# A change to a kernel

A Trainium2 kernel in raw Bass. Each change is traced through the code before it is run; then its result is given, and at the end why.

## The inputs

The reference program's inputs, by name, type and shape:

~~~text
x: float32 [64, 128, 256]
adj: int32 [64, 128, 128]
L0_gnn_ln1_g: float32 [256]
L0_gnn_ln1_b: float32 [256]
L0_gnn_ln2_g: float32 [256]
L0_gnn_ln2_b: float32 [256]
L0_gnn_wq: float32 [256, 256]
L0_gnn_bq: float32 [256]
L0_gnn_wk: float32 [256, 256]
L0_gnn_bk: float32 [256]
L0_gnn_wv: float32 [256, 256]
L0_gnn_bv: float32 [256]
L0_gnn_wo: float32 [256, 256]
L0_gnn_bo: float32 [256]
L0_gnn_w1: float32 [256, 1024]
L0_gnn_b1: float32 [1024]
L0_gnn_w2: float32 [1024, 256]
L0_gnn_b2: float32 [256]
L1_gnn_Wq: float32 [256, 256]
L1_gnn_Wk: float32 [256, 256]
L1_gnn_Wv: float32 [256, 256]
L1_gnn_Wo: float32 [256, 256]
L1_gnn_bo: float32 [256]
L1_gnn_gamma: float32 [256]
L1_gnn_beta: float32 [256]
~~~

## The kernel

This version passes the check below. Parts that the changes do not touch are left out, as marked.

~~~python
import concourse.bass as bass
from concourse import mybir
from contextlib import ExitStack
GRAPHS, NODES, D = 64, 128, 256
HEADS = 8
HD = D // HEADS
HIDDEN = 4 * D
PER = 4
GROUPS = GRAPHS // PER + 1
TOK = PER * NODES
KT = D // 128
HT = HIDDEN // 128
# ... lines 13 to 18 left out
ALL = slice(None)
def size(g):
    return 2 if isinstance(g, int) and g in (0, GROUPS - 1) else PER
def pairs(g):
    return range(size(g) // 2)
def graph0(g):
    return 0 if isinstance(g, int) and g == 0 else PER * g - 2
def pair0(g):
    return 0 if isinstance(g, int) and g == 0 else 2 * g - 1
def ln0(g):
# ... lines 29 to 34 stand in the diff
    return slice(2 * q, 2 * q + 2)
def build(nc, x, adj, ln1_g, ln1_b, ln2_g, ln2_b, wq, bq, wk, bk, wv, bv, wo, bo, w1, b1, w2, b2,
          wq1, wk1, wv1, wo1, bo1, gamma, beta, out):
    f32, f32r, i32 = mybir.dt.float32, mybir.dt.float32r, mybir.dt.int32
    ALU, ACT = mybir.AluOpType, mybir.ActivationFunctionType
    def group_of(t, inner, g):
        if isinstance(g, int) and g == 0:
            return t[0:2].rearrange(f"b {inner} -> n b {inner[-1]}")
        if isinstance(g, int) and g == GROUPS - 1:
            return t[GRAPHS - 2:GRAPHS].rearrange(f"b {inner} -> n b {inner[-1]}")
        return t[2:GRAPHS - 2].rearrange(f"(g b) {inner} -> g n b {inner[-1]}", b=PER)[g - 1]
    with ExitStack() as ctx:
        def sb(name, shape, dt=f32):
            return ctx.enter_context(nc.sbuf_tensor(name, shape, dt))
        def sem(name):
            return ctx.enter_context(nc.semaphore(name))
# ... lines 51 to 54 left out
        w1_p = parts("w1", [128, KT, HIDDEN])
        w2_p = parts("w2", [128, HT, D])
        qk1_p = parts("qk1", [128, KT, D])
        vo1_p = parts("vo1", [128, KT, D])
# ... lines 59 to 66 left out
        rows = {n: sb(n + "_r", [128, D]) for n in ("bo", "b2", "bo1", "gamma", "beta")}
        ident = sb("ident", [128, 128])
        minus_half = sb("minus_half", [128, PER])
        probe = sb("probe", [128, 1])
        xs = sb("xs", [128, PER, D])
# ... lines 72 to 75 left out
        adj_s = sb("adj_s", [128, PER, NODES])
        bias0 = sb("bias0", [128, PER, NODES])
        pen1 = sb("pen1", [128, PER, NODES])
        x_bo = sb("x_bo", [128, PER, D])
        nx = sb("nx", [128, PER, D])
        nxT = parts("nxT", [128, KT, TOK])
        qT = sb("qT", [128, KT, TOK])
        kT = sb("kT", [128, KT, TOK])
# ... lines 84 to 90 left out
        x1 = sb("x1", [128, PER, D])
        x1_b2 = sb("x1_b2", [128, PER, D])
        n2T = parts("n2T", [128, KT, TOK])
        hT = parts("hT", [128, HT, TOK])
        x2 = sb("x2", [128, PER, D])
        x2T_f = sb("x2T_f", [128, KT, TOK])
        x2T = parts("x2T", [128, KT, TOK])
        tT = sb("tT", [128, KT, TOK])
        vo = sb("vo", [128, PER, D])
        p1 = sb("p1", [128, PER, NODES])
        p1T = sb("p1T", [128, PER, NODES])
        neg_max1 = sb("neg_max1", [128, PER])
# ... lines 103 to 108 stand in the diff
            return flat(t).rearrange("p (t n) -> p t n", t=KT)
        raw = {"wk": x1[:, 0:KT, :], "wq": x1[:, KT:2 * KT, :], "wv": square(pen1[:, :, :]),
               "wq1": x2[:, 0:KT, :], "wk1": x2[:, KT:2 * KT, :],
               "wv1": square(p1[:, :, :]), "wo1": square(p1T[:, :, :])}
        w1_raw = (flat(x2T_f[:, :, :]), flat(tT[:, :, :]))
        w2_raw = (y[:, :, :], vo[:, :, :])
# ... lines 115 to 121 stand in the diff
        down_bank = (4, 5)
# ... lines 123 to 128 stand in the diff
        adj_load = sem("adj_load")
        out_store = sem("out_store")
# ... lines 131 to 142 left out
        pe_t, pe_vo = sem("pe_t"), sem("pe_vo")
# ... lines 144 to 147 left out
        act_n2T = sem("act_n2T")
        act_h, act_h_hi = sem("act_h"), sem("act_h_hi")
        act_x2T, act_x2T_hi = sem("act_x2T"), sem("act_x2T_hi")
        act_t, act_vo = sem("act_t"), sem("act_vo")
        act_p1, act_p1T = sem("act_p1"), sem("act_p1T")
        ln_dve = {n: sem(f"ln{n}_dve") for n in (1, 2, 3)}
# ... lines 154 to 156 left out
        dve_n2T = sem("dve_n2T")
        dve_h = sem("dve_h")
        dve_x2 = sem("dve_x2")
        dve_x2T = sem("dve_x2T")
        dve_t, dve_vo = sem("dve_t"), sem("dve_vo")
        dve_s1, dve_r1 = sem("dve_s1"), sem("dve_r1")
        dve_y = sem("dve_y")
        dve_out = sem("dve_out")
        ln_pool = {n: sem(f"ln{n}_pool") for n in (1, 2, 3)}
        pool_adj, pool_pen0, pool_edge = sem("pool_adj"), sem("pool_pen0"), sem("pool_edge")
        pool_bias = sem("pool_bias")
        pool_pen1, pool_adj_f = sem("pool_pen1"), sem("pool_adj_f")
        pool_xbo, pool_x1b, pool_x2b = sem("pool_xbo"), sem("pool_x1b"), sem("pool_x2b")
        pool_out = sem("pool_out")
        row_loads = [(rows["bo"], bo), (rows["b2"], b2), (rows["bo1"], bo1), (rows["gamma"], gamma),
                     (rows["beta"], beta)]
        VECS_ALL, ROWS_ALL, L1_ALL = 16 * len(vectors), 16 * len(row_loads), 16 * 4
        block = ctx.enter_context(nc.Block())
        @block.sync
        def _(sp):
            def load_x(g):
                sp.wait_ge(ln_dve[1], ln0(g))
# ... lines 179 to 199 left out
            for t in range(KT):
                sp.dma_start(w1_raw[t], w1[128 * t:128 * t + 128]).then_inc(w_load["w1"], 16)
# ... lines 202 to 209 left out
            with sp.Fori(4, GROUPS - 1) as g:
                load_adj(g)
                load_x(g)
# ... lines 213 to 223 stand in the diff
            mm, tr = nc.tensor.matmul, nc.tensor.transpose
            def mm3(out, a, b, first=True, last=True):
                (a_hi, a_lo), (b_hi, b_lo) = a, b
                mm(out, a_hi, b_hi, start=first, stop=False)
                mm(out, a_hi, b_lo, start=False, stop=False)
                return mm(out, a_lo, b_hi, start=False, stop=last)
            def both(p, *index):
                return [part[index] for part in p]
            def nodes(b):
                return slice(128 * b, 128 * b + 128)
            def row(b):
                return slice(D * (b % 2), D * (b % 2) + D)
# ... lines 236 to 297 left out
            def project_q(g, m, B=False):
                if m == 0:
                    pe.wait_ge(act_k, 2 * g + 1)
                elif B:
                    pe.wait_ge(dve_t, g - 1)
                for t in range(KT):
                    last = mm3(bank[q_bank[m]][:, toks(g)], both(wq_p, ALL, t, nodes(m)), both(nxT, ALL, t, toks(g)),
                               t == 0, t == KT - 1)
                last.then_inc(pe_q, 1)
# ... lines 307 to 326 left out
            def p_transpose(g, q):
                for r in range(HPT):
                    pe.wait_ge(dve_p, 4 * (pair0(g) + q) + r + 1)
                    for place in range(4):
                        last = tr(bank[r][:, nodes(place)], p_s[:, r, place, :], ident[:, :])
                    last.then_inc(pe_pT, 1)
            def attend(g, q):
                pe.wait_ge(act_pT, 2 * (pair0(g) + q) + 2)
                pe.wait_ge(dve_pT, 2 * (pair0(g) + q) + 2)
                pe.wait_ge(act_v, pair0(g) + q + 1)
                for place in range(4):
                    b, t = 2 * q + place // 2, place % 2
                    for r in range(HPT):
                        last = mm(bank[av_bank][HD * r:HD * r + HD, nodes(place)], v[:, b, HPT * t + r, :],
                                  pT[:, r, place, :], start=True, stop=True, tile_position=(0, HD * r))
                last.then_inc(pe_av, 1)
            def out_project(g, q):
                pe.wait_ge(dve_attn, pair0(g) + q + 1)
                for b in range(2):
                    for t in range(KT):
                        last = mm(bank[wo_bank][:, row(b)], avT[:, 2 * b + t, :], wo_f[:, t, :],
                                  start=(t == 0), stop=(t == KT - 1))
                last.then_inc(pe_wo, 1)
            def n2_transpose(g, P, B):
                if P:
                    pe.wait_ge(act_k, 2 * g + 4)
                if B:
                    pe.wait_ge(act_t, g)
# ... lines 355 to 365 stand in the diff
                elif j == 2:
                    pe.wait_ge(dve_y, graph0(g) - 2 if not isinstance(g, int) or g > 1 else graph0(g))
                elif j == 3:
                    pe.wait_ge(dve_y, graph0(g))
# ... lines 370 to 376 stand in the diff
                if q == 0:
                    pe.wait_ge(dve_h, HT * g + 5)
                for b in (2 * q, 2 * q + 1):
# ... lines 380 to 399 stand in the diff
                if P:
                    pe.wait_ge(act_q, 2 * g + 5)
                pe.wait_ge(act_t, g + 1)
# ... lines 403 to 409 stand in the diff
                if A:
# ... lines 411 to 423 stand in the diff
                pe.wait_ge(act_vo, g + 1)
                if size(g) > 2:
# ... lines 426 to 432 stand in the diff
                A2 = A and size(ga) > 2
                if B:
                    if isinstance(gb, int) and gb == 0:
# ... lines 436 to 485 left out
                    project_k(gp, 1)
                if B:
# ... lines 488 to 497 stand in the diff
                    scores(gp, 0)
                if B:
                    for q in pairs(gb):
                        vo_project(gb, q, A)
                    p1_transpose(gb)
                if P and size(gp) > 2:
                    if B:
                        pe.wait_ge(dve_s1, gb + 1)
# ... lines 506 to 511 stand in the diff
            shift_v()
            pe.wait_ge(dve_nxT, 2)
# ... lines 514 to 524 left out
            turn(1, 0, None)
            turn(2, 1, 0)
            turn(3, 2, 1)
# ... lines 528 to 535 stand in the diff
            for n, src, k in vectors:
                act.dma_start(vec_rows[first_col[n]:first_col[n] + k, :], src.rearrange("(t p) -> t p", p=128)).then_inc(vec_load, 16)
            def identity(dst, src, **kw):
                return run(dst, src, ACT.Identity, **kw)
# ... lines 540 to 554 left out
            def layer1_high(k):
                w, scale = ((qk1_p, SCALE1), (vo1_p, 1.0))[k]
                act.wait_ge(pe_l1_mm, 1 + k)
                run(w[0][:, :, :], bank[7 - k][:, :].rearrange("p (m d) -> p m d", m=KT), ACT.Copy,
                    scale=scale).then_inc(act_hi, 1)
# ... lines 560 to 568 left out
            def q_copy(g, t):
                act.wait_ge(pe_q, 2 * g + t + 1)
                run(qT[:, t, toks(g)], bank[q_bank[t]][:, toks(g)], ACT.Identity, bias=cols["bq"][:, t:t + 1]).then_inc(act_q, 1)
            def v_copy(g, q):
                act.wait_ge(pe_v, pair0(g) + q + 1)
                act.wait_ge(pe_av, pair0(g) - 1 if q == 0 and not (isinstance(g, int) and g < 2) else pair0(g))
                identity(v[:, of_pair(q), :, :],
                         bank[v_bank[q]][:, :].rearrange("p (b h d) -> p b h d", b=2, h=HEADS)).then_inc(act_v, 1)
            def exps(g, q, r):
                act.wait_ge(dve_s, 4 * (pair0(g) + q) + r + 1)
                for place in range(4):
                    last = run(bank[r][:, NODES * place:NODES * place + NODES], p_s[:, r, place, :], ACT.Exp, scale=-1.0,
                               bias=neg_max[:, r, place:place + 1], accum_out=psum[:, r, place:place + 1])
                last.then_inc(act_p, 1)
            def pT_copy(g, q, r):
                act.wait_ge(pe_pT, 4 * (pair0(g) + q) + r + 1)
                run(pT[:, r, :, :], bank[r][:, :].rearrange("p (h n) -> p h n", h=4), ACT.Identity).then_inc(act_pT, 1)
# ... lines 586 to 595 stand in the diff
                identity(hT[0][:, j, toks(g)], h).then_inc(act_h_hi, 1)
# ... lines 597 to 622 stand in the diff
                A2 = A and size(ga) > 2
                if B:
                    run(probe[:, :], minus_half[:, 0:1], ACT.Gelu)
# ... lines 626 to 654 left out
                    k_copy(gp, 1)
                if B:
# ... lines 657 to 666 stand in the diff
                    exps1(gb)
                if P:
# ... lines 669 to 672 left out
                if P:
                    exps(gp, 0, 1)
                    if size(gp) > 2:
# ... lines 676 to 681 stand in the diff
            high("wk", wk_p, cols["ln1_g"])
            act.wait_ge(dve_shift, 1)
# ... lines 684 to 694 left out
            turn(1, 0, None)
            turn(2, 1, 0)
            turn(3, 2, 1)
# ... lines 698 to 705 stand in the diff
            V.memset(minus_half[:, :], -0.5).then_inc(dve_half, 1)
            def low(dst, src, hi, gain=None):
                if gain is None:
                    return V.tensor_tensor(dst, src, hi.bitcast(f32), ALU.subtract)
                return V.scalar_tensor_tensor(out=dst, in0=src, scalar=gain, in1=hi.bitcast(f32),
                                              op0=ALU.mult, op1=ALU.subtract)
            def shifts_kq():
                dve.wait_ge(pe_shift, 1)
                V.tensor_tensor(cols["bk"], bank[2][:, 0:KT], cols["bk"], ALU.add).then_inc(dve_shift, 1)
                V.tensor_tensor(cols["bq"], bank[2][:, KT:2 * KT], cols["bq"], ALU.add).then_inc(dve_shift, 1)
                dve.wait_ge(dve_shift, 3)
                V.tensor_scalar(cols["bq"], cols["bq"], SCALE0, None, ALU.mult).then_inc(dve_shift, 1)
# ... lines 718 to 745 left out
            def l1_copy(i, n):
                dve.wait_ge(pe_l1, 1 + i)
                V.tensor_copy(l1_T[n], bank[6 + i % 2][:, :].rearrange("p (c d) -> p c d", c=KT)).then_inc(dve_l1, 1)
            def l1_low(k, n, w, scale):
# ... lines 750 to 760 stand in the diff
                    V.bn_aggr(t["mv"][:, b, :], t["stats"][:, b, :]).then_inc(s, 1)
                dve.wait_ge(s, ln0(g) + 2 * k)
# ... lines 763 to 769 stand in the diff
                    V.tensor_scalar(dst[:, b, :], src[:, b, :], t["mv"][:, b, 0:1], t["rstd"][:, b:b + 1],
# ... lines 771 to 777 stand in the diff
                normed(1, g, xs, nx)
            def nxT_low(g):
                for t in range(KT):
                    dve.wait_ge(act_nxT, 2 * g + t + 1)
                    low(nxT[1][:, t, toks(g)], bank[nx_bank[t]][:, toks(g)], nxT[0][:, t, toks(g)]).then_inc(dve_nxT, 1)
            def biased(g, q, r):
                dve.wait_ge(pe_s, pair0(g) + q + 1)
# ... lines 785 to 792 left out
            def divided(g, q, r):
                count = 4 * (pair0(g) + q) + r + 1
# ... lines 795 to 799 left out
            def pT_copy(g, q, r):
                dve.wait_ge(pe_pT, 4 * (pair0(g) + q) + r + 1)
                V.tensor_copy(pT[:, r, :, :], bank[r][:, :].rearrange("p (h n) -> p h n", h=4)).then_inc(dve_pT, 1)
            def attn_copy(g, q):
                dve.wait_ge(pe_av, pair0(g) + q + 1)
                V.tensor_copy(avT[:, :, :], bank[av_bank][:, :].rearrange("p (h n) -> p h n", h=4)).then_inc(dve_attn, 1)
            def residual1(g, q, B):
                dve.wait_ge(pe_wo, pair0(g) + q + 1)
                if q == 0:
                    dve.wait_ge(pool_xbo, g + 1)
                    if B:
                        dve.wait_ge(pool_x1b, g)
                V.tensor_tensor(x1[:, of_pair(q), :], bank[wo_bank][:, :].rearrange("p (b d) -> p b d", b=2),
                                x_bo[:, of_pair(q), :], ALU.add).then_inc(dve_x1, 1)
# ... lines 814 to 854 stand in the diff
            def residual3(g, q):
# ... lines 856 to 879 stand in the diff
                if C:
                    sums3(gc)
# ... lines 882 to 891 left out
                if C:
                    moments(3, gc)
                if B:
# ... lines 895 to 907 stand in the diff
                if C:
                    norm3(gc)
# ... lines 910 to 948 left out
                if A2:
# ... lines 950 to 952 left out
                    residual1(ga, 1, B)
                if B:
                    x2T_low(gb)
# ... lines 956 to 965 stand in the diff
                    biased1(gb)
                if P:
# ... lines 968 to 981 left out
                if P:
                    divided(gp, 0, 1)
                    divided(gp, 0, 2)
# ... lines 985 to 990 stand in the diff
            moments(1, 0)
            dve.wait_ge(dve_cols, 1)
            V.tensor_scalar(ln1_gs[:, :], cols["ln1_g"], SCALE0, None, ALU.mult).then_inc(dve_shift, 1)
# ... lines 994 to 1004 left out
            turn(1, 0, None, None)
            turn(2, 1, 0, None)
            turn(3, 2, 1, 0)
# ... lines 1008 to 1019 stand in the diff
            P.memset(ident[:, :], 0.0).then_inc(pool_ident, 1)
            pool.wait_ge(pool_ident, 1)
            P.affine_select(out=ident[:, :], in_=ident[:, :], compare_op=ALU.not_equal, fill=1.0, base=0,
                            pattern=[[-1, 128]], channel_multiplier=1).then_inc(pool_ident, 1)
            def row_of(n, k):
                return rows[n][:, None, :].to_broadcast([128, k, D])
# ... lines 1026 to 1032 stand in the diff
                pool.wait_ge(pool_adj_f, g)
                pool.sem_inc(stand_pool, 1)
# ... lines 1035 to 1037 left out
                P.tensor_scalar(pen0[:, 0:k, :], adj_g[:, 0:k, :], 0.0, MASKED, ALU.is_le, ALU.mult).then_inc(pool_pen0, 1)
# ... lines 1039 to 1046 left out
            def bias(g):
# ... lines 1048 to 1052 left out
            def mask1(g):
                k = size(g)
                pool.wait_ge(dve_s1, g)
                pool.wait_ge(pool_adj_f, g + 1)
                pool.sem_inc(stand_pool, 1)
                P.tensor_scalar(pen1[:, 0:k, :], adj_f[:, 0:k, :], 0.0, MASKED, ALU.is_equal, ALU.mult).then_inc(pool_pen1, 1)
# ... lines 1059 to 1064 left out
            def first_x_plus_bo():
                pool.wait_ge(x_bo_load, 16)
                pool.wait_ge(dve_shift, 7)
                P.tensor_tensor(x_bo[:, 0:2, :], x_bo[:, 0:2, :], row_of("bo", 2), ALU.add).then_inc(pool_xbo, 1)
            def x_plus_bo(g):
                k = size(g)
                pool.wait_ge(x_load, 16 * g + 16)
                pool.wait_ge(dve_x1, pair0(g))
                P.tensor_tensor(x_bo[:, 0:k, :], xs[:, 0:k, :], row_of("bo", k), ALU.add).then_inc(pool_xbo, 1)
            def x1_plus_b2(g):
                k = size(g)
                pool.wait_ge(dve_x1, pair0(g) + k // 2)
                pool.wait_ge(dve_x2, pair0(g))
                P.tensor_tensor(x1_b2[:, 0:k, :], x1[:, 0:k, :], row_of("b2", k), ALU.add).then_inc(pool_x1b, 1)
# ... lines 1079 to 1091 stand in the diff
                    first_x_plus_bo()
                if C:
                    rstd(3, gc)
                if P:
                    rstd(1, gp)
                    pool.wait_ge(ln_dve[1], ln_end(gp))
                if not B:
                    rstd(2, ga)
                    pool.wait_ge(ln_dve[2], ln_end(ga))
# ... lines 1101 to 1109 left out
                if A and B:
                    rstd(2, ga)
                    pool.wait_ge(ln_dve[2], ln_end(ga))
                if P:
                    x_plus_bo(gp)
                if A:
                    x1_plus_b2(ga)
# ... lines 1117 to 1122 stand in the diff
            bias(0)
            move_up(0)
            turn(1, 0, None, None)
            turn(2, 1, 0, None)
            turn(3, 2, 1, 0)
# ... lines 1128 to 1138 stand in the diff
        'L1_gnn_gamma', 'L1_gnn_beta']
def kernel(**inputs):
# ... lines 1141 to 1154 left out
~~~

## The check

Each version is built for the chip and then run in the instruction-level simulator with its race detector on. The run must end, and the outputs must be finite and agree with the reference within bounds. A version can fail by a data race, a semaphore race, a deadlock, NaN or inf, wrong values, a read of memory that it has not written, or a refusal by the build. The simulator fills memory that was never written with NaN and refuses most reads of bytes that still belong to an earlier tile.

## Change 1, to the kernel above

~~~diff
--- before.py
+++ after.py
@@ -29,6 +29,8 @@
     return 0 if isinstance(g, int) and g == 0 else 13 * g - 6
 def ln_end(g):
     return ln0(g) + 3 * size(g) + 1
+def is_last(g):
+    return isinstance(g, int) and g == GROUPS - 1
 def toks(g):
     return slice(0, NODES * size(g))
 def of_pair(q):
@@ -103,6 +105,11 @@
         sum1 = sb("sum1", [128, PER])
         rsum1 = sb("rsum1", [128, PER])
         y = sb("y", [128, PER, D])
+        own = {"x2": xs[:, 0:2, :], "y": xs[:, 2:4, :], "x2T_f": qT, "x2T": nxT, "tT": kT, "vo": x_bo,
+               "p1": adj_s, "p1T": bias0}
+        usual = {"x2": x2, "y": y, "x2T_f": x2T_f, "x2T": x2T, "tT": tT, "vo": vo, "p1": p1, "p1T": p1T}
+        def home(n, g):
+            return (own if is_last(g) else usual)[n]
         def flat(t):
             return t.rearrange("p t n -> p (t n)")
         def square(t):
@@ -115,7 +122,9 @@
         l1_T = {"wq1": x1_b2[:, 0:KT, :], "wk1": x1_b2[:, KT:2 * KT, :], "wv1": x1[:, 0:KT, :]}
         bv_cols = x1[:, KT, :].rearrange("p (t n) -> p t n", t=KT)
         lns = {n: dict(stats=sb(f"stats{n}", [128, PER, 6]), mv=sb(f"mv{n}", [128, PER, 2]),
-                       ve=sb(f"ve{n}", [128, PER]), rstd=sb(f"rstd{n}", [128, PER])) for n in (1, 2, 3)}
+                       ve=sb(f"ve{n}", [128, PER]), rstd=sb(f"rstd{n}", [128, PER])) for n in (1, 2, 3, 4)}
+        def ln_of(n, g):
+            return lns[4 if n == 3 and is_last(g) else n]
         bank = [ctx.enter_context(nc.psum_tensor(f"bank{i}", [128, 512], f32)) for i in range(8)]
         av_bank, wo_bank = 0, 1
         up_bank = (4, 5, 6, 7)
@@ -123,6 +132,11 @@
         nx_bank, k_bank, q_bank, v_bank = (6, 7), (5, 6), (5, 4), (6, 5)
         x2_bank, t_bank, s1_bank, vo_bank = (7, 4), (7, 4), 5, (6, 7)
         p1_bank, av1_bank, n2_bank = 4, (6, 7), (6, 7)
+        usual_banks = dict(up=up_bank, down=down_bank, n2=n2_bank, x2=x2_bank, t=t_bank, s1=s1_bank, vo=vo_bank,
+                           p1=p1_bank, av1=av1_bank)
+        own_banks = dict(up=(0, 1, 2, 3), down=(0,), n2=(2, 3), x2=(2, 3), t=(2, 3), s1=1, vo=(0,), p1=3, av1=(2,))
+        def at(n, g):
+            return (own_banks if is_last(g) else usual_banks)[n]
         w_load = {n: sem(f"{n}_load") for n in ("wk", "wq", "wv", "wo", "w1", "w2", "l1")}
         vec_load, row_load = sem("vec_load"), sem("row_load")
         x_load, x_bo_load = sem("x_load"), sem("x_bo_load")
@@ -213,11 +227,13 @@
                 store(g - 3)
             load_adj(GROUPS - 1)
             load_x(GROUPS - 1)
-            for g in range(GROUPS - 4, GROUPS - 1):
+            for g in range(GROUPS - 4, GROUPS - 2):
                 store(g)
-            for b, finished, count in ((0, pool_out, 2 * GROUPS), (1, dve_out, 2)):
-                sp.wait_ge(finished, count)
-                sp.dma_start(out[GRAPHS - 2 + b], y[:, b, :]).then_inc(out_store, 16)
+            sp.wait_ge(dve_out, PER)
+            sp.dma_start(group_of(out, "n d", GROUPS - 2), y[:, :, :]).then_inc(out_store, 16)
+            for b in range(2):
+                sp.wait_ge(dve_out, PER + b + 1)
+                sp.dma_start(out[GRAPHS - 2 + b], home("y", GROUPS - 1)[:, b, :]).then_inc(out_store, 16)
             sp.wait_ge(out_store, 16 * (GROUPS + 1))
         @block.tensor
         def _(pe):
@@ -355,11 +371,15 @@
                 pe.wait_ge(ln_dve[2], ln_end(g))
                 for t in range(KT):
                     for b in range(size(g)):
-                        last = tr(bank[n2_bank[t]][:, nodes(b)], nx[:, b, 128 * t:128 * t + 128], ident[:, :])
+                        last = tr(bank[at("n2", g)[t]][:, nodes(b)], nx[:, b, 128 * t:128 * t + 128], ident[:, :])
                     last.then_inc(pe_n2T, 1)
             def mlp_up(g, j, A):
                 if j == 0:
                     pe.wait_ge(dve_n2T, 2 * g + 2)
+                if is_last(g):
+                    if j >= 4:
+                        pe.wait_ge(dve_h, HT * g + j - 3)
+                elif j == 0:
                     pe.wait_ge(act_p1T, g)
                 elif j == 1 and A:
                     pe.wait_ge(act_v, pair0(g + 1) + size(g + 1) // 2)
@@ -370,7 +390,7 @@
                 elif j >= 4:
                     pe.wait_ge(dve_h, HT * g + j - 3)
                 for t in range(KT):
-                    last = mm3(bank[up_bank[j % 4]][:, toks(g)], both(w1_p, ALL, t, nodes(j)), both(n2T, ALL, t, toks(g)),
+                    last = mm3(bank[at("up", g)[j % 4]][:, toks(g)], both(w1_p, ALL, t, nodes(j)), both(n2T, ALL, t, toks(g)),
                                t == 0, t == KT - 1)
                 last.then_inc(pe_up, 1)
             def mlp_down(g, q):
@@ -380,20 +400,21 @@
                     for j in range(HT):
                         if b == 0:
                             pe.wait_ge(dve_h, HT * g + j + 1)
-                        last = mm3(bank[down_bank[q]][:, row(b)], both(hT, ALL, j, nodes(b)), both(w2_p, ALL, j),
+                        last = mm3(bank[at("down", g)[q]][:, row(b)], both(hT, ALL, j, nodes(b)), both(w2_p, ALL, j),
                                    j == 0, j == HT - 1)
                 last.then_inc(pe_down, 1)
             def x2_transpose(g):
                 pe.wait_ge(dve_x2, pair0(g) + size(g) // 2)
                 for t in range(KT):
                     for b in range(size(g)):
-                        last = tr(bank[x2_bank[t]][:, nodes(b)], x2[:, b, 128 * t:128 * t + 128], ident[:, :])
+                        last = tr(bank[at("x2", g)[t]][:, nodes(b)], home("x2", g)[:, b, 128 * t:128 * t + 128], ident[:, :])
                     last.then_inc(pe_x2T, 1)
             def t_project(g):
                 pe.wait_ge(dve_x2T, 2 * g + 2)
                 for m in range(KT):
                     for t in range(KT):
-                        last = mm3(bank[t_bank[m]][:, toks(g)], both(qk1_p, ALL, t, nodes(m)), both(x2T, ALL, t, toks(g)),
+                        last = mm3(bank[at("t", g)[m]][:, toks(g)], both(qk1_p, ALL, t, nodes(m)),
+                                   both(home("x2T", g), ALL, t, toks(g)),
                                    t == 0, t == KT - 1)
                     last.then_inc(pe_t, 1)
             def scores1(g, P):
@@ -403,7 +424,7 @@
                 pe.wait_ge(dve_t, g + 1)
                 for b in range(size(g)):
                     for t in range(KT):
-                        last = mm(bank[s1_bank][:, nodes(b)], tT[:, t, nodes(b)], x2T_f[:, t, nodes(b)],
+                        last = mm(bank[at("s1", g)][:, nodes(b)], home("tT", g)[:, t, nodes(b)], home("x2T_f", g)[:, t, nodes(b)],
                                   start=(t == 0), stop=(t == KT - 1))
                 last.then_inc(pe_s1, 1)
             def vo_project(g, q, A):
@@ -411,13 +432,13 @@
                     pe.wait_ge(dve_n2T, 2 * g + 3 + q)
                 for b in (2 * q, 2 * q + 1):
                     for t in range(KT):
-                        last = mm3(bank[vo_bank[q]][:, row(b)], both(x2T, ALL, t, nodes(b)), both(vo1_p, ALL, t),
+                        last = mm3(bank[at("vo", g)[q]][:, row(b)], both(home("x2T", g), ALL, t, nodes(b)), both(vo1_p, ALL, t),
                                    t == 0, t == KT - 1)
                 last.then_inc(pe_vo, 1)
             def p1_transpose(g):
                 pe.wait_ge(act_p1, graph0(g) + size(g))
                 for b in range(size(g)):
-                    last = tr(bank[p1_bank][:, nodes(b)], p1[:, b, :], ident[:, :])
+                    last = tr(bank[at("p1", g)][:, nodes(b)], home("p1", g)[:, b, :], ident[:, :])
                 last.then_inc(pe_p1T, 1)
             def attend1(g):
                 pe.wait_ge(act_p1T, g + 1)
@@ -426,7 +447,7 @@
                     pe.wait_ge(dve_vo, g)
                 for q in pairs(g):
                     for b in (2 * q, 2 * q + 1):
-                        last = mm(bank[av1_bank[q]][:, row(b)], p1T[:, b, :], vo[:, b, :], start=True, stop=True)
+                        last = mm(bank[at("av1", g)[q]][:, row(b)], home("p1T", g)[:, b, :], home("vo", g)[:, b, :], start=True, stop=True)
                     last.then_inc(pe_av1, 1)
             def turn(gp, ga, gb):
                 P, A, B = gp is not None, ga is not None, gb is not None
@@ -488,10 +509,9 @@
                     t_project(gb)
                 if P:
                     project_q(gp, 0)
+                    project_q(gp, 1, B)
                 if A:
                     n2_transpose(ga, P, B)
-                if P:
-                    project_q(gp, 1, B)
                 if B:
                     scores1(gb, P)
                 if P:
@@ -506,6 +526,39 @@
                     project_v(gp, 1)
                 if B:
                     attend1(gb)
+            def last_turn(ga, gb):
+                for j in range(4):
+                    mlp_up(gb, j, True)
+                p_transpose(ga, 0)
+                mlp_up(gb, 4, True)
+                attend(ga, 0)
+                mlp_up(gb, 5, True)
+                out_project(ga, 0)
+                mlp_up(gb, 6, True)
+                mlp_up(gb, 7, True)
+                mlp_down(gb, 0)
+                n2_transpose(ga, False, False)
+                mlp_down(gb, 1)
+                for j in range(4):
+                    mlp_up(ga, j, False)
+                x2_transpose(gb)
+                mlp_up(ga, 4, False)
+                mlp_up(ga, 5, False)
+                t_project(gb)
+                mlp_up(ga, 6, False)
+                mlp_up(ga, 7, False)
+                scores1(gb, False)
+                vo_project(gb, 0, False)
+                mlp_down(ga, 0)
+                p1_transpose(gb)
+                x2_transpose(ga)
+                vo_project(gb, 1, False)
+                t_project(ga)
+                attend1(gb)
+                scores1(ga, False)
+                vo_project(ga, 0, False)
+                p1_transpose(ga)
+                attend1(ga)
             vector_columns()
             shifts_kq()
             norm_transpose(0)
@@ -528,8 +581,7 @@
             with pe.Fori(3, GROUPS - 2) as g:
                 turn(g + 1, g, g - 1)
             turn(GROUPS - 1, GROUPS - 2, GROUPS - 3)
-            turn(None, GROUPS - 1, GROUPS - 2)
-            turn(None, None, GROUPS - 1)
+            last_turn(GROUPS - 1, GROUPS - 2)
         @block.scalar
         def _(act):
             run = nc.scalar.activation
@@ -586,10 +638,10 @@
             def n2T_copy(g):
                 for t in range(KT):
                     act.wait_ge(pe_n2T, 2 * g + t + 1)
-                    identity(n2T[0][:, t, toks(g)], bank[n2_bank[t]][:, toks(g)]).then_inc(act_n2T, 1)
+                    identity(n2T[0][:, t, toks(g)], bank[at("n2", g)[t]][:, toks(g)]).then_inc(act_n2T, 1)
             def gelu(g, j):
                 act.wait_ge(pe_up, HT * g + j + 1)
-                h = bank[up_bank[j % 4]][:, toks(g)]
+                h = bank[at("up", g)[j % 4]][:, toks(g)]
                 run(h, h, ACT.Gelu, bias=cols["b1"][:, j:j + 1]).then_inc(act_h, 1)
                 act.wait_ge(act_h, HT * g + j + 1)
                 act.wait_ge(pe_down, pair0(g))
@@ -597,26 +649,27 @@
             def x2T_copy(g):
                 for t in range(KT):
                     act.wait_ge(pe_x2T, 2 * g + t + 1)
-                    identity(x2T_f[:, t, toks(g)], bank[x2_bank[t]][:, toks(g)]).then_inc(act_x2T, 1)
+                    identity(home("x2T_f", g)[:, t, toks(g)], bank[at("x2", g)[t]][:, toks(g)]).then_inc(act_x2T, 1)
             def x2T_high(g):
                 for t in range(KT):
                     act.wait_ge(act_x2T, 2 * g + t + 1)
-                    identity(x2T[0][:, t, toks(g)], x2T_f[:, t, toks(g)]).then_inc(act_x2T_hi, 1)
+                    identity(home("x2T", g)[0][:, t, toks(g)], home("x2T_f", g)[:, t, toks(g)]).then_inc(act_x2T_hi, 1)
             def t_copy(g):
                 act.wait_ge(pe_t, 2 * g + 1)
-                run(tT[:, 0, toks(g)], bank[t_bank[0]][:, toks(g)], ACT.Identity).then_inc(act_t, 1)
+                run(home("tT", g)[:, 0, toks(g)], bank[at("t", g)[0]][:, toks(g)], ACT.Identity).then_inc(act_t, 1)
             def exps1(g):
                 act.wait_ge(dve_s1, g + 1)
                 act.wait_ge(dve_r1, g)
                 for b in range(size(g)):
-                    run(p1[:, b, :], p1[:, b, :], ACT.Exp, scale=-1.0, bias=neg_max1[:, b:b + 1],
+                    p = home("p1", g)[:, b, :]
+                    run(p, p, ACT.Exp, scale=-1.0, bias=neg_max1[:, b:b + 1],
                         accum_out=sum1[:, b:b + 1]).then_inc(act_p1, 1)
-            def vo_copy(g):
-                act.wait_ge(pe_vo, pair0(g) + 1)
-                run(vo[:, 0:2, :], bank[vo_bank[0]][:, :].rearrange("p (b d) -> p b d", b=2), ACT.Identity).then_inc(act_vo, 1)
+            def vo_copy(g, q=0):
+                act.wait_ge(pe_vo, pair0(g) + q + 1)
+                run(home("vo", g)[:, of_pair(q), :], bank[at("vo", g)[q]][:, :].rearrange("p (b d) -> p b d", b=2), ACT.Identity).then_inc(act_vo, 1)
             def p1T_copy(g):
                 act.wait_ge(pe_p1T, g + 1)
-                run(p1T[:, 0:size(g), :], bank[p1_bank][:, toks(g)].rearrange("p (b n) -> p b n", b=size(g)),
+                run(home("p1T", g)[:, 0:size(g), :], bank[at("p1", g)][:, toks(g)].rearrange("p (b n) -> p b n", b=size(g)),
                     ACT.Identity).then_inc(act_p1T, 1)
             def turn(gp, ga, gb):
                 P, A, B = gp is not None, ga is not None, gb is not None
@@ -657,10 +710,9 @@
                     t_copy(gb)
                 if P:
                     q_copy(gp, 0)
+                    q_copy(gp, 1)
                 if A:
                     n2T_copy(ga)
-                if P:
-                    q_copy(gp, 1)
                 if not B:
                     high_w2()
                 if B:
@@ -676,6 +728,34 @@
                         v_copy(gp, 1)
                     exps(gp, 0, 2)
                     exps(gp, 0, 3)
+            def last_turn(ga, gb):
+                run(probe[:, :], minus_half[:, 0:1], ACT.Gelu)
+                gelu(gb, 0)
+                gelu(gb, 1)
+                pT_copy(ga, 0, 0)
+                pT_copy(ga, 0, 2)
+                for j in range(2, HT):
+                    gelu(gb, j)
+                n2T_copy(ga)
+                for j in range(4):
+                    gelu(ga, j)
+                x2T_copy(gb)
+                x2T_high(gb)
+                gelu(ga, 4)
+                gelu(ga, 5)
+                t_copy(gb)
+                gelu(ga, 6)
+                gelu(ga, 7)
+                run(probe[:, :], minus_half[:, 0:1], ACT.Exp)
+                exps1(gb)
+                p1T_copy(gb)
+                x2T_copy(ga)
+                x2T_high(ga)
+                vo_copy(gb, 1)
+                t_copy(ga)
+                exps1(ga)
+                vo_copy(ga)
+                p1T_copy(ga)
             act.wait_ge(dve_half, 1)
             run(probe[:, :], minus_half[:, 0:1], ACT.Exp)
             act.wait_ge(dve_cols, 1)
@@ -698,8 +778,7 @@
             with act.Fori(3, GROUPS - 2) as g:
                 turn(g + 1, g, g - 1)
             turn(GROUPS - 1, GROUPS - 2, GROUPS - 3)
-            turn(None, GROUPS - 1, GROUPS - 2)
-            turn(None, None, GROUPS - 1)
+            last_turn(GROUPS - 1, GROUPS - 2)
         @block.vector
         def _(dve):
             V = nc.vector
@@ -750,11 +829,11 @@
                 dve.wait_ge(act_hi, SPLIT[n])
                 low(w[1][:, :, :], bank[7 - k][:, :].rearrange("p (m d) -> p m d", m=KT), w[0][:, :, :],
                     scale).then_inc(dve_lo, 1)
-            def sums(n, src, graphs):
+            def sums(n, g, src, graphs):
                 for b in graphs:
-                    V.bn_stats(lns[n]["stats"][:, b, :], src[:, b, :]).then_inc(ln_dve[n], 1)
+                    V.bn_stats(ln_of(n, g)["stats"][:, b, :], src[:, b, :]).then_inc(ln_dve[n], 1)
             def moments(n, g):
-                t, s, k = lns[n], ln_dve[n], size(g)
+                t, s, k = ln_of(n, g), ln_dve[n], size(g)
                 dve.wait_ge(s, ln0(g) + k)
                 dve.sem_inc(stand_dve, 1)
                 for b in range(k):
@@ -763,7 +842,7 @@
                 dve.wait_ge(ln_pool[n], g)
                 V.tensor_scalar(t["ve"][:, 0:k], t["mv"][:, 0:k, 1], EPS, None, ALU.add).then_inc(s, 1)
             def normed(n, g, src, dst):
-                t, s = lns[n], ln_dve[n]
+                t, s = ln_of(n, g), ln_dve[n]
                 dve.wait_ge(ln_pool[n], g + 1)
                 dve.sem_inc(stand_dve, 1)
                 for b in range(size(g)):
@@ -771,7 +850,7 @@
                                     ALU.subtract, ALU.mult).then_inc(s, 1)
             def sums1(g):
                 dve.wait_ge(x_load, 16 * g + 16)
-                sums(1, xs, range(size(g)))
+                sums(1, g, xs, range(size(g)))
             def norm1(g):
                 if not (isinstance(g, int) and g < 2):
                     dve.wait_ge(pe_n2T, 2 * g - 2)
@@ -814,41 +893,43 @@
             def sums2(g, q):
                 dve.wait_ge(dve_x1, pair0(g) + q + 1)
                 dve.sem_inc(stand_dve, 1)
-                sums(2, x1, (2 * q, 2 * q + 1))
+                sums(2, g, x1, (2 * q, 2 * q + 1))
             def norm2(g):
                 normed(2, g, x1, nx)
             def n2T_low(g):
                 for t in range(KT):
                     dve.wait_ge(act_n2T, 2 * g + t + 1)
-                    low(n2T[1][:, t, toks(g)], bank[n2_bank[t]][:, toks(g)], n2T[0][:, t, toks(g)]).then_inc(dve_n2T, 1)
+                    low(n2T[1][:, t, toks(g)], bank[at("n2", g)[t]][:, toks(g)], n2T[0][:, t, toks(g)]).then_inc(dve_n2T, 1)
             def h_low(g, j):
                 dve.wait_ge(act_h_hi, HT * g + j + 1)
-                low(hT[1][:, j, toks(g)], bank[up_bank[j % 4]][:, toks(g)], hT[0][:, j, toks(g)]).then_inc(dve_h, 1)
+                low(hT[1][:, j, toks(g)], bank[at("up", g)[j % 4]][:, toks(g)], hT[0][:, j, toks(g)]).then_inc(dve_h, 1)
             def residual2(g, q):
                 dve.wait_ge(pe_down, pair0(g) + q + 1)
                 if q == 0:
                     dve.wait_ge(pool_x1b, g + 1)
-                    dve.wait_ge(dve_y, graph0(g))
-                V.tensor_tensor(x2[:, of_pair(q), :], bank[down_bank[q]][:, :].rearrange("p (b d) -> p b d", b=2),
+                    if not is_last(g):
+                        dve.wait_ge(dve_y, graph0(g))
+                V.tensor_tensor(home("x2", g)[:, of_pair(q), :], bank[at("down", g)[q]][:, :].rearrange("p (b d) -> p b d", b=2),
                                 x1_b2[:, of_pair(q), :], ALU.add).then_inc(dve_x2, 1)
             def x2T_low(g):
                 for t in range(KT):
                     dve.wait_ge(act_x2T_hi, 2 * g + t + 1)
-                    low(x2T[1][:, t, toks(g)], bank[x2_bank[t]][:, toks(g)], x2T[0][:, t, toks(g)]).then_inc(dve_x2T, 1)
+                    x_p = home("x2T", g)
+                    low(x_p[1][:, t, toks(g)], bank[at("x2", g)[t]][:, toks(g)], x_p[0][:, t, toks(g)]).then_inc(dve_x2T, 1)
             def t_copy(g):
                 dve.wait_ge(pe_t, 2 * g + 2)
-                V.tensor_copy(tT[:, 1, toks(g)], bank[t_bank[1]][:, toks(g)]).then_inc(dve_t, 1)
+                V.tensor_copy(home("tT", g)[:, 1, toks(g)], bank[at("t", g)[1]][:, toks(g)]).then_inc(dve_t, 1)
             def biased1(g):
                 dve.wait_ge(pe_s1, g + 1)
                 dve.wait_ge(pool_pen1, g + 1)
                 dve.sem_inc(stand_dve, 1)
                 for b in range(size(g)):
-                    last = V.tensor_tensor_reduce(p1[:, b, :], bank[s1_bank][:, NODES * b:NODES * b + NODES],
+                    last = V.tensor_tensor_reduce(home("p1", g)[:, b, :], bank[at("s1", g)][:, NODES * b:NODES * b + NODES],
                                                   pen1[:, b, :], -1.0, -3.0 * MASKED, ALU.add, ALU.min, neg_max1[:, b:b + 1])
                 last.then_inc(dve_s1, 1)
-            def vo_copy(g):
-                dve.wait_ge(pe_vo, pair0(g) + 2)
-                V.tensor_copy(vo[:, 2:4, :], bank[vo_bank[1]][:, :].rearrange("p (b d) -> p b d", b=2)).then_inc(dve_vo, 1)
+            def vo_copy(g, q=1):
+                dve.wait_ge(pe_vo, pair0(g) + q + 1)
+                V.tensor_copy(vo[:, of_pair(q), :], bank[at("vo", g)[q]][:, :].rearrange("p (b d) -> p b d", b=2)).then_inc(dve_vo, 1)
             def inverse_sums1(g):
                 dve.wait_ge(act_p1, graph0(g) + size(g))
                 V.reciprocal(rsum1[:, 0:size(g)], sum1[:, 0:size(g)]).then_inc(dve_r1, 1)
@@ -856,24 +937,33 @@
                 if q == 0:
                     dve.wait_ge(dve_r1, g + 1)
                     dve.wait_ge(pool_x2b, g + 1)
-                    dve.wait_ge(out_store, 16 * g)
+                    if not is_last(g):
+                        dve.wait_ge(out_store, 16 * g)
                 dve.wait_ge(pe_av1, pair0(g) + q + 1)
                 for b in (2 * q, 2 * q + 1):
-                    V.scalar_tensor_tensor(out=y[:, b, :], in0=bank[av1_bank[q]][:, D * (b % 2):D * (b % 2) + D],
-                                           scalar=rsum1[:, b:b + 1], in1=x2[:, b, :],
+                    V.scalar_tensor_tensor(out=home("y", g)[:, b, :], in0=bank[at("av1", g)[q]][:, D * (b % 2):D * (b % 2) + D],
+                                           scalar=rsum1[:, b:b + 1], in1=home("x2", g)[:, b, :],
                                            op0=ALU.mult, op1=ALU.add).then_inc(dve_y, 1)
             def sums3(g):
                 dve.wait_ge(dve_y, graph0(g) + size(g))
                 dve.sem_inc(stand_dve, 1)
-                sums(3, y, range(size(g)))
+                sums(3, g, home("y", g), range(size(g)))
             def norm3(g):
-                normed(3, g, y, y)
-            def finish_last():
-                half = y[:, 1, :]
-                dve.wait_ge(ln_dve[3], ln_end(GROUPS - 1))
-                V.tensor_tensor(half, half, rows["gamma"][:, :], ALU.mult).then_inc(dve_out, 1)
-                dve.wait_ge(dve_out, 1)
-                V.tensor_tensor(half, half, rows["beta"][:, :], ALU.add).then_inc(dve_out, 1)
+                normed(3, g, home("y", g), home("y", g))
+            def gained3(g):
+                o, t = home("y", g), ln_of(3, g)
+                dve.wait_ge(ln_dve[3], ln0(g) + 2 * size(g))
+                dve.wait_ge(row_load, ROWS_ALL)
+                for b in range(size(g)):
+                    V.scalar_tensor_tensor(out=o[:, b, :], in0=o[:, b, :], scalar=t["mv"][:, b, 0:1], in1=rows["gamma"][:, :],
+                                           op0=ALU.subtract, op1=ALU.mult).then_inc(ln_dve[3], 1)
+            def shifted3(g):
+                o, t = home("y", g), ln_of(3, g)
+                dve.wait_ge(ln_pool[3], g + 1)
+                dve.wait_ge(ln_dve[3], ln_end(g))
+                for b in range(size(g)):
+                    V.scalar_tensor_tensor(out=o[:, b, :], in0=o[:, b, :], scalar=t["rstd"][:, b:b + 1], in1=rows["beta"][:, :],
+                                           op0=ALU.mult, op1=ALU.add).then_inc(dve_out, 1)
             def turn(gp, ga, gb, gc):
                 P, A, B, C = gp is not None, ga is not None, gb is not None, gc is not None
                 A2 = A and size(ga) > 2
@@ -895,13 +985,12 @@
                     h_low(gb, 1)
                 else:
                     l1_copy(2, "wv1")
-                if P:
-                    sums1(gp)
-                if B:
-                    h_low(gb, 2)
                 if A:
                     attn_copy(ga, 0)
-                if P:
+                if B:
+                    h_low(gb, 2)
+                if P:
+                    sums1(gp)
                     moments(1, gp)
                 if B:
                     h_low(gb, 3)
@@ -956,10 +1045,10 @@
                 if A2:
                     sums2(ga, 1)
                     moments(2, ga)
-                if B:
-                    t_copy(gb)
                 if A and B:
                     norm2(ga)
+                if B:
+                    t_copy(gb)
                 if A:
                     n2T_low(ga)
                 if B:
@@ -985,6 +1074,55 @@
                     divided(gp, 0, 3)
                 if not B:
                     low_w2()
+            def last_turn(ga, gb, gc):
+                sums3(gc)
+                h_low(gb, 0)
+                pT_copy(ga, 0, 1)
+                pT_copy(ga, 0, 3)
+                moments(3, gc)
+                h_low(gb, 1)
+                attn_copy(ga, 0)
+                h_low(gb, 2)
+                h_low(gb, 3)
+                norm3(gc)
+                residual1(ga, 0, True)
+                h_low(gb, 4)
+                sums2(ga, 0)
+                moments(2, ga)
+                h_low(gb, 5)
+                h_low(gb, 6)
+                norm2(ga)
+                h_low(gb, 7)
+                residual2(gb, 0)
+                n2T_low(ga)
+                residual2(gb, 1)
+                for j in range(4):
+                    h_low(ga, j)
+                x2T_low(gb)
+                h_low(ga, 4)
+                h_low(ga, 5)
+                t_copy(gb)
+                h_low(ga, 6)
+                h_low(ga, 7)
+                biased1(gb)
+                vo_copy(gb, 0)
+                inverse_sums1(gb)
+                residual2(ga, 0)
+                x2T_low(ga)
+                t_copy(ga)
+                for q in pairs(gb):
+                    residual3(gb, q)
+                biased1(ga)
+                sums3(gb)
+                inverse_sums1(ga)
+                moments(3, gb)
+                gained3(gb)
+                residual3(ga, 0)
+                sums3(ga)
+                moments(3, ga)
+                shifted3(gb)
+                gained3(ga)
+                shifted3(ga)
             dve.wait_ge(pe_cols, 1)
             V.tensor_copy(vec_cols[:, :], bank[4][:, 0:COLS]).then_inc(dve_cols, 1)
             sums1(0)
@@ -1008,12 +1146,7 @@
             with dve.Fori(3, GROUPS - 2) as g:
                 turn(g + 1, g, g - 1, g - 2)
             turn(GROUPS - 1, GROUPS - 2, GROUPS - 3, GROUPS - 4)
-            turn(None, GROUPS - 1, GROUPS - 2, GROUPS - 3)
-            turn(None, None, GROUPS - 1, GROUPS - 2)
-            sums3(GROUPS - 1)
-            moments(3, GROUPS - 1)
-            norm3(GROUPS - 1)
-            finish_last()
+            last_turn(GROUPS - 1, GROUPS - 2, GROUPS - 3)
         @block.gpsimd
         def _(pool):
             P = nc.gpsimd
@@ -1026,7 +1159,8 @@
             def rstd(n, g):
                 k = size(g)
                 pool.wait_ge(ln_dve[n], ln0(g) + 2 * k + 1)
-                P.tensor_tensor(lns[n]["rstd"][:, 0:k], lns[n]["ve"][:, 0:k], minus_half[:, 0:k], ALU.pow).then_inc(ln_pool[n], 1)
+                t = ln_of(n, g)
+                P.tensor_tensor(t["rstd"][:, 0:k], t["ve"][:, 0:k], minus_half[:, 0:k], ALU.pow).then_inc(ln_pool[n], 1)
             def adjacency(g):
                 k = size(g)
                 pool.wait_ge(adj_load, 16 * g + 16)
@@ -1079,13 +1213,16 @@
             def x2_plus_bo(g):
                 k = size(g)
                 pool.wait_ge(pe_x2T, 2 * g + 2)
-                P.tensor_tensor(x2[:, 0:k, :], x2[:, 0:k, :], row_of("bo1", k), ALU.add).then_inc(pool_x2b, 1)
+                x = home("x2", g)
+                P.tensor_tensor(x[:, 0:k, :], x[:, 0:k, :], row_of("bo1", k), ALU.add).then_inc(pool_x2b, 1)
             def gain(g, graphs):
                 pool.wait_ge(ln_dve[3], ln_end(g) - size(g) + graphs)
-                P.tensor_tensor(y[:, 0:graphs, :], y[:, 0:graphs, :], row_of("gamma", graphs), ALU.mult).then_inc(pool_out, 1)
+                o = home("y", g)
+                P.tensor_tensor(o[:, 0:graphs, :], o[:, 0:graphs, :], row_of("gamma", graphs), ALU.mult).then_inc(pool_out, 1)
             def offset(g, graphs):
                 pool.wait_ge(pool_out, 2 * g + 1)
-                P.tensor_tensor(y[:, 0:graphs, :], y[:, 0:graphs, :], row_of("beta", graphs), ALU.add).then_inc(pool_out, 1)
+                o = home("y", g)
+                P.tensor_tensor(o[:, 0:graphs, :], o[:, 0:graphs, :], row_of("beta", graphs), ALU.add).then_inc(pool_out, 1)
             def turn(gp, ga, gb, gc):
                 P, A, B, C = gp is not None, ga is not None, gb is not None, gc is not None
                 if not B:
@@ -1117,6 +1254,19 @@
                     mask1(ga)
                 if P:
                     move_up(gp)
+            def last_turn(ga, gb, gc):
+                rstd(3, gc)
+                pool.wait_ge(ln_dve[3], ln_end(gc))
+                gain(gc, size(gc))
+                offset(gc, size(gc))
+                rstd(2, ga)
+                pool.wait_ge(ln_dve[2], ln_end(ga))
+                x1_plus_b2(ga)
+                x2_plus_bo(gb)
+                mask1(ga)
+                x2_plus_bo(ga)
+                rstd(3, gb)
+                rstd(3, ga)
             rstd(1, 0)
             adjacency(0)
             edges(0)
@@ -1128,11 +1278,7 @@
             with pool.Fori(3, GROUPS - 2) as g:
                 turn(g + 1, g, g - 1, g - 2)
             turn(GROUPS - 1, GROUPS - 2, GROUPS - 3, GROUPS - 4)
-            turn(None, GROUPS - 1, GROUPS - 2, GROUPS - 3)
-            turn(None, None, GROUPS - 1, GROUPS - 2)
-            rstd(3, GROUPS - 1)
-            gain(GROUPS - 1, 1)
-            offset(GROUPS - 1, 1)
+            last_turn(GROUPS - 1, GROUPS - 2, GROUPS - 3)
 _INS = ['x', 'adj', 'L0_gnn_ln1_g', 'L0_gnn_ln1_b', 'L0_gnn_ln2_g', 'L0_gnn_ln2_b', 'L0_gnn_wq', 'L0_gnn_bq',
         'L0_gnn_wk', 'L0_gnn_bk', 'L0_gnn_wv', 'L0_gnn_bv', 'L0_gnn_wo', 'L0_gnn_bo', 'L0_gnn_w1', 'L0_gnn_b1',
         'L0_gnn_w2', 'L0_gnn_b2', 'L1_gnn_Wq', 'L1_gnn_Wk', 'L1_gnn_Wv', 'L1_gnn_Wo', 'L1_gnn_bo',
~~~

### Trace

1. Hunks, in order, with GROUPS = 17, so ga = 16 (size 2), gb = 15 (size 4), gc = 14.
 - `is_last`.
 - `own`/`usual`/`home`: group 16 puts x2 and y in xs, x2T_f in qT, x2T in nxT, tT in kT, vo in x_bo, p1 in adj_s, p1T in bias0.
 - Fourth layer-norm set, `ln_of`.
 - `own_banks`/`at`: group 16 uses up 0-3, down 0, n2/x2/t 2 and 3, s1 1, vo 0, p1 3, av1 2.
 - SP: stores of groups 15 and 16 wait on `dve_out`.
 - PE: `mlp_up` skips bank waits for group 16, banks go through `at`, `project_q(gp, 1, B)` moves before `n2_transpose`, and `last_turn` is added.
 - ACT: same swap for `q_copy(gp, 1)`; `vo_copy` takes q; `last_turn`.
 - DVE: `attn_copy` earlier, `sums1` later, `norm2` before `t_copy`; `gained3`, `shifted3`, `last_turn`.
 - Pool: `home`, `ln_of`, `last_turn`.

2. Constants: pair0(15)=29, pair0(16)=31, graph0(15)=58, graph0(16)=62, ln0(15)=189, ln_end(15)=202=ln0(16), ln_end(16)=209.

3. Do the homes keep their shape and type? xs, x_bo, qT, kT, adj_s and bias0 are fp32 by `sb`, with shapes at least those used. nxT comes from `parts` with the same shape as x2T. Only 2 graphs are used, so xs[:, 2:4] holds y. These are legal.

4. Are old readers of the homes finished? residual2(16) writes xs[:, 0:2]; pool's `x_plus_bo(16)` reads it. `residual1(16)` has waited `pool_xbo` >= 17. qT, kT and nxT are read by PE in projections and scores of 16; x2T_copy(16) waits `pe_x2T` >= 33, and matmuls complete in program order by the Trainium skill's TensorE page. x_bo is last read by residual1(16), long before `pe_vo` = 32. biased1(16) writes adj_s after `pool_pen1` >= 17, and mask1(16) follows move_up(16) through `pool_adj_f` >= 17. The bodies of move_up and adjacency are left out. bias0's DVE reads precede p1T_copy(16) by the chain through divided, attend and so on.

5. Banks of `mlp_up(16, 0..3)` have no bank wait. Could bank 0-3 still be in use? j = 0 waits `dve_n2T` >= 34. n2T_low(16) on DVE follows attn_copy (bank 0), residual1 (bank 1) and its own reads of banks 2 and 3, themselves after ACT's n2T_copy. All four banks are free. n2_transpose(16) into 2 and 3 comes after `attend`, which waited `act_pT` and `dve_pT` >= 64. j >= 4 waits `dve_h` >= 128+j-3. Closed.

6. Group 15's banks. x2_transpose(15) goes to 7 and 4 after `dve_x2` >= 31; bank 7 was released by h_low(15,7), 4 by residual2(15,0). t_project waits `dve_x2T` >= 32. scores1 in bank 5: residual2(15,1) has read it. vo_project(15,0) has A false and so no n2T wait; bank 6 was last read by h_low(15,6), bank 7 by ACT t_copy, which scores1 waited for by `act_t` >= 16. p1_transpose into 4 follows `dve_t` >= 16. attend1(15) on 6 and 7 waits `act_vo` >= 16 and `dve_vo` >= 15, the two readers.

7. Group 16's later banks. mlp_down(16) in bank 0 waits `dve_h` >= 133, the h_low(16,4) read of bank 0. x2_transpose to 2 and 3 follows h_low(16,6) and (16,7), covered by `dve_h` >= 136. t_project to 2 and 3 follows `dve_x2T` >= 34. scores1 in 1: last read h_low(16,5). vo_project in 0: `dve_x2` >= 32 was waited. p1_transpose in 3: DVE t_copy, waited by scores1. attend1 in 2: ACT t_copy, waited likewise. Concurrent users always sit in different banks.

8. Single buffers shared by 15 and 16. n2T: n2_transpose(16) follows mlp_up(15,7) on PE. hT: `gelu` waits `pe_down` >= 31, after mlp_down(15,1). neg_max1: biased1(16) comes after inverse_sums1(15), which waits `act_p1` >= 62, so exps1(15) has read it. sum1: exps1(16) waits `dve_r1` >= 16. rsum1: residual3(15) precedes inverse_sums1(16) on DVE, and sums3(15) between them waits `dve_y` >= 62. x1_b2: x1_plus_b2(16) waits `dve_x2` >= 31. pen1: mask1(16) waits `dve_s1` >= 16. vo: its last reader attend1(14) precedes the `pe_vo` counts 30 and 31 on PE.

9. Counts of layer norm 3. Group 15: 4 stats, 4 aggr, 1 ve, 4 gained: 189+13=202, which shifted3(15) awaits. gained3(16) awaits 206 = 202+2+2. Then 207 for ve and 209. Pool's rstd awaits 198 and 207; DVE's gained3 can push the count further, but all increments come from one ordered engine and the one waited for is reached first. moments(3,16) waits `ln_pool[3]` >= 16, after rstd(3,15); it writes set 4 in any case. shifted3 waits `ln_pool[3]` >= 16 and >= 17.

10. Arithmetic: (y - mean)*gamma, then *rstd + beta, equals the former result. gained3 waits for mv by ln0+2k and for `row_load`.

11. Stores. SP stores up to 12 in and after the loop, then 13 and 14, then group 15 after `dve_out` >= 4, then `dve_out` >= 5 and 6. Total stores 18, and the final wait is 16*18. residual3(15) waits `out_store` >= 240, that is stores 0..14. `pool_out` reaches 30 by group 14.

12. Is there a cycle in last_turn? PE up4(15) needs h_low 0; attend needs pT copies that ACT and DVE issue after gelu 1 and h_low 0. up5 needs h_low 1, up6 h_low 2 after attn_copy, whose attend is earlier on PE. residual1 needs out_project, issued before up6. norm2(16) needs rstd(2,16), behind rstd(3,14) and gain/offset(14). mlp_down(15,0) needs h_low 7, after norm2; no loop. mlp_up(16,4) needs h_low(16,0), ahead of x2T_low(15). ACT's x2T_copy(16) needs residual2(16), after inverse_sums1(15), after exps1(15), already issued on ACT. ACT's vo_copy(15,1) follows x2T_high(16); PE issues vo_project(15,1) after x2_transpose(16). DVE t_copy(16) needs t_project(16), which precedes attend1(15). mask1(16) waits biased1(15). No cycle.

13. Swaps in the steady turn, e.g. turn(4, 3, 2). PE project_q(4,1) waits `dve_t` >= 3, now after norm2(3) on DVE, which needs pool's rstd(2,3), needing moments(2,3); out_project is earlier. norm2 over nx: nxT_low(4) must precede it; between residual1(ga,1) and norm2 the printed calls contain none, and PE's k projections need it before t_project, so it lies earlier. Bank 4 is freed by t_copy(2); p1_transpose(2) into it follows exps1, after q_copy(4,1) on ACT. Banks 6 and 7 keep their `act_k` and `act_t` waits.

14. attn_copy before h_low(gb,2): this deadlocks only if PE issues mlp_up(gb,6) before attend(ga,0). That PE order is in left-out lines 436-485 and so is unknown; last_turn places attend before up5. sums1 later needs only x_load, and moments(1) follows it as before.

15. Weighing: no fault is found. The riskiest access is group 16's mlp_up into banks 0-3 with no bank wait, closed by `pe.wait_ge(dve_n2T, 2 * g + 2)`. Residual risk lies in the left-out order of step 14 and pool bodies of step 4. The forecast is a pass.

Verdict before the run: it passes the check (chance of passing: 82 in 100).

### Result

The version passed the check. It also gave the right result on a Trainium2 chip.

## Why change 1 passed

A near version deadlocked:

~~~text
DeadlockException: Deadlock detected!
simulate(): machine quiescent with 6 timeline(s) still parked — deadlock:
  Core 0: DVE waits for an instruction of its own.
  The program has branches, so an instruction said to be still to come may never run.
  Core 0: DVE is stuck at I-4753 (EventSemaphore, just before kernel.py:840): ln3_dve (Sem160) is 200 and must be >= 204. DVE I-4754 (BNStatsAggregate, kernel.py:840) would add 1, but comes 1 instruction after this wait, on the same engine; 2 more instructions would add to it.
[cut]
~~~

From that version to this one:

~~~diff
--- before.py
+++ after.py
@@ -176,5 +176,5 @@
         dve_s1, dve_r1 = sem("dve_s1"), sem("dve_r1")
         dve_y = sem("dve_y")
-        dve_gain, dve_out = sem("dve_gain"), sem("dve_out")
+        dve_out = sem("dve_out")
         ln_pool = {n: sem(f"ln{n}_pool") for n in (1, 2, 3)}
         pool_adj, pool_pen0, pool_edge = sem("pool_adj"), sem("pool_pen0"), sem("pool_edge")
@@ -957,9 +957,9 @@
                 for b in range(size(g)):
                     V.scalar_tensor_tensor(out=o[:, b, :], in0=o[:, b, :], scalar=t["mv"][:, b, 0:1], in1=rows["gamma"][:, :],
-                                           op0=ALU.subtract, op1=ALU.mult).then_inc(dve_gain, 1)
+                                           op0=ALU.subtract, op1=ALU.mult).then_inc(ln_dve[3], 1)
             def shifted3(g):
                 o, t = home("y", g), ln_of(3, g)
                 dve.wait_ge(ln_pool[3], g + 1)
-                dve.wait_ge(dve_gain, graph0(g) - graph0(GROUPS - 2) + size(g))
+                dve.wait_ge(ln_dve[3], ln_end(g))
                 for b in range(size(g)):
                     V.scalar_tensor_tensor(out=o[:, b, :], in0=o[:, b, :], scalar=t["rstd"][:, b:b + 1], in1=rows["beta"][:, :],
~~~

The easiest place to break was the count of `ln_dve[3]`. `ln_end(g)` is `ln0(g) + 3 * size(g) + 1`, so each group owes three increments per graph plus one. Group 15 no longer calls `norm3`, whose `normed` supplied the last four.

In this version `gained3` ends in `.then_inc(ln_dve[3], 1)`. Group 15 therefore runs 189 + 4 stats + 4 aggregates + 1 `ve` + 4 gains = 202 = `ln0(16)`. `sums3(16)` adds 2, and `dve.wait_ge(s, ln0(g) + k)` in `moments` asks for 204 and gets it.

The near version put those four increments on `dve_gain`. Group 15 then ended at 198, `sums3(16)` brought it to 200, and the wait needed 204. The message says exactly this: `ln3_dve (Sem160) is 200 and must be >= 204`. The increments still to come are two aggregates and one `ve`, all behind the wait on DVE, which matches "1 instruction after this wait" and "2 more".

The deciding rule comes from the code: waits use absolute totals from `ln0` and `ln_end`, so a step that replaces `normed` must pay its increments on the same semaphore. `shifted3` can then wait on `ln_end(g)`. The simulator and the chip run both passed.

The trace in hindsight. Step 9 decided it: "4 stats, 4 aggr, 1 ve, 4 gained: 189+13=202". It did not write out the 204 that `moments(3, 16)` awaits, though 202 + 2 meets it.

Step 11 has one slip: "SP stores up to 12 in and after the loop". The printed `store(g - 3)` is inside the loop whose last trip is g = 15, so store 12 falls in the loop. Its other counts hold: 18 stores, 240 and 30.

Step 14 left open PE's order of `attend` and `mlp_up(gb, 6)` in left-out lines, and step 4 left open the Pool bodies. The pass settles both for this program in the simulator; the chip gave the right result too.

To carry over. When a last pass replaces a helper whose increments feed absolute waits such as `ln0(g) + k`, recount that semaphore across the group boundary and check that the replacement adds the same number to the same semaphore.
